# A change to a kernel

A Trainium2 kernel in raw Bass. Each change is traced through the code before it is run; then its result is given, and at the end why.

## The inputs

The reference program's inputs, by name, type and shape:

~~~text
x: float32 [16, 64, 256]
ctx_2048: float32 [16, 64, 256]
mask_BxS2_bk0: bool [16, 64]
L0_attn_Wq: float32 [256, 256]
L0_attn_Wk: float32 [256, 256]
L0_attn_Wv: float32 [256, 256]
L0_attn_Wo: float32 [256, 256]
L0_ffn_w_router: float32 [8, 256]
L0_ffn_wg: float32 [8, 640, 256]
L0_ffn_wu: float32 [8, 640, 256]
L0_ffn_wd: float32 [8, 256, 640]
L0_ffn_sg: float32 [2, 640, 256]
L0_ffn_su: float32 [2, 640, 256]
L0_ffn_sd: float32 [2, 256, 640]
L1_attn_Wq: float32 [256, 256]
L1_attn_Wk: float32 [256, 64]
L1_attn_Wv: float32 [256, 64]
L1_attn_Wo: float32 [256, 256]
L1_attn_lam: float32 [16]
L1_ffn_router_w: float32 [16, 256]
L1_ffn_expert_bias: float32 [16]
L1_ffn_gate_proj: float32 [16, 256, 224]
L1_ffn_up_proj: float32 [16, 256, 224]
L1_ffn_down_proj: float32 [16, 224, 256]
~~~

## The kernel

This version passes the check below. Parts that the changes do not touch are left out, as marked.

~~~python
from contextlib import ExitStack
import numpy as np
import concourse.bass as bass
from concourse import mybir
F32 = mybir.dt.float32
F32R = mybir.dt.float32r
BF16 = mybir.dt.bfloat16
U8 = mybir.dt.uint8
ALU = mybir.AluOpType
ACT = mybir.ActivationFunctionType
AX = mybir.AxisListType.X
P = 128
BATCH, SEQ, D = 16, 64, 256
# ... lines 14 to 16 left out
B2 = P // SEQ
HEADS, HD = 16, 16
PAIRS = HEADS // 2
CH = HEADS // C
KV = 4
JP = 2
EPS = 1e-5
# ... lines 24 to 29 left out
HALVES, HT = 2, TOKENS // 2
SHARED_CHUNKS = SHARED0 * I0 // P
# ... lines 32 to 37 left out
BLOCKS1 = FIXED1 + MORE1
# ... lines 39 to 59 left out
        self.eng, self.sem, self.per_round = eng, sem, per_round
    def start(self, i, n=0):
        self.base, self.n = i * self.per_round, n
    def done(self, ins):
        ins.then_inc(self.sem, 1)
        self.n += 1
    def wait(self):
        self.eng.wait_ge(self.sem, self.base + self.n)
    def end(self):
        assert self.n == self.per_round, (self.n, self.per_round)
def bc(ap, axis, n):
    ap = ap.unsqueeze(axis)
    shape = list(ap.shape)
    shape[axis] = n
    return ap.broadcast_to(shape)
def decoder_kernel(nc, x, consts, routing, w_attn0, ctx_rows, ctx_cols, ctx_lhs, blank_values, mask, w_shared0, w_routed0, w_attn1, lam, bias1, w_ffn1,
                   out, ctx_dram, blank_ctx, rows0_dram, y0_dram, rows1_dram, y1_dram):
    with ExitStack() as whole:
        X = whole.enter_context(nc.sbuf_tensor("X", [P, TILES, D], F32))
        K = whole.enter_context(nc.sbuf_tensor("K", [P, K_ALL], F32))
        KR = whole.enter_context(nc.sbuf_tensor("KR", [P, R_ALL], F32))
        ps = whole.enter_context(nc.psum_tensor("ps", [P, 8, 512], F32))
        dest0 = whole.enter_context(nc.sbuf_tensor("dest0", [P, TOP0, TILES], mybir.dt.int32))
        wk0 = whole.enter_context(nc.sbuf_tensor("wk0", [P, TOP0, TILES], F32))
        with nc.sbuf_tensor("XN", [P, TILES, D], F32) as XN, \
                nc.sbuf_tensor("xh", [P, C, TOKENS], F32R) as xh, \
                nc.sbuf_tensor("xl", [P, C, TOKENS], F32R) as xl, \
                nc.sbuf_tensor("logits0", [P, TILES, E0], F32) as logits0, ExitStack() as early:
# ... lines 88 to 106 left out
def attention0(nc, x, consts, routing, w_attn, ctx_rows, ctx_cols, mask, X, XN, xh, xl, K, KR, ps, logits, rows_dram,
# ... lines 108 to 110 left out
    with ctx:
        def sb(name, shape, dt=F32):
            return ctx.enter_context(nc.sbuf_tensor("a_" + name, shape, dt))
        def slots(name, shape, dt=F32):
            return [sb(f"{name}{s}", shape, dt) for s in range(2)]
        def sem(name):
            semaphores.append(nc.alloc_semaphore("a_" + name))
            return semaphores[-1]
# ... lines 119 to 121 left out
        half = sb("half", [P, 2])
# ... lines 123 to 130 left out
        stats = [slots(f"stats{k}", [P, 6]) for k in range(3)]
        mv = [slots(f"mv{k}", [P, 2]) for k in range(3)]
        veps = [slots(f"veps{k}", [P, 1]) for k in range(3)]
        rstd = [slots(f"rstd{k}", [P, 1]) for k in range(3)]
        shift_by = [slots(f"shift_by{k}", [P, 1]) for k in range(3)]
        xn = slots("xn", [P, D])
        xn1 = slots("xn1", [P, D])
        xT = slots("xT", [P, C, P])
# ... lines 139 to 144 left out
        mx = slots("mx", [P, HEADS])
# ... lines 146 to 171 left out
        var_ready = [sem(f"var_ready{k}") for k in range(3)]
        rstd_ready = [sem(f"rstd_ready{k}") for k in range(3)]
        xn_ready = [sem(f"xn_ready{k}") for k in range(3)]
# ... lines 175 to 184 left out
        scored = sem("scored")
        shifted = sem("shifted")
# ... lines 187 to 213 left out
        def bank(s, n):
# ... lines 215 to 218 left out
        def _(sp):
            sp.dma_start(K[:], consts).then_inc(k_loaded, 16)
            sp.dma_start(X[:, 0:2], x[:, 0:2]).then_inc(x_loaded[0], 16)
            sp.dma_start(W[:], w_attn).then_inc(w_loaded, 16)
            sp.dma_start(X[:, 2:TILES], x[:, 2:TILES]).then_inc(x_loaded[1], 16)
# ... lines 224 to 250 left out
        def _(pool):
            nc.gpsimd.memset(half[:], -0.5).then_inc(half_set, 1)
# ... lines 253 to 261 left out
            def rsqrt(t, k):
# ... lines 263 to 265 left out
                pool.wait_ge(var_ready[k], t + 1)
                step.done(nc.gpsimd.tensor_tensor(rstd[k][s][:], veps[k][s][:], half[:, 0:1], ALU.pow))
                step.wait()
                nc.gpsimd.tensor_scalar(shift_by[k][s][:], mv[k][s][:, 0:1], rstd[k][s][:], -1.0, ALU.mult, ALU.mult
                                        ).then_inc(rstd_ready[k], 1)
# ... lines 271 to 291 left out
        def _(dve):
# ... lines 293 to 295 left out
            def set_masks():
                nc.vector.tensor_copy(idb[:], ident)
                nc.vector.tensor_copy(causal[:], K[:, K_CAUSAL:K_CAUSAL + SEQ]).then_inc(causal_set, 1)
                dve.wait_ge(mask_loaded, 16 * (1 + B2))
# ... lines 300 to 304 left out
                dve.wait_ge(maskf_set, 1 + B2)
                nc.vector.tensor_scalar(maskneg[:], maskf[:], 1.0, -NEG, ALU.subtract, ALU.mult).then_inc(masks_set, 1)
            def normalise(t, k):
# ... lines 308 to 312 left out
                nc.vector.tensor_scalar(veps[k][s][:], mv[k][s][:, 1:2], EPS, None, ALU.add).then_inc(var_ready[k], 1)
# ... lines 314 to 334 left out
            def place_k(t, c):
# ... lines 336 to 340 left out
                nc.vector.tensor_tensor(
                    Kbd[s][:, c].rearrange("p b (h k) -> p b h k", h=CH), bc(kT[:, c], 2, CH),
                    bc(bc(K[:, K_H16:K_H16 + CH], 1, B2), 3, SEQ), ALU.mult).then_inc(k_placed, 1)
            def shift(t, c):
                if t is None:
                    return
                s, part = t % 2, slice(c * CH, (c + 1) * CH)
                dve.wait_ge(scored, t * C + c + 1)
                sc = bank(s, 1 + c).rearrange("p (h k) -> p h k", k=SEQ)
                step.done(nc.vector.tensor_reduce(mx[s][:, part], sc, AX, ALU.max))
                step.wait()
                nc.vector.tensor_tensor(e[s][:, part], sc, bc(mx[s][:, part], 2, SEQ), ALU.subtract).then_inc(shifted, 1)
# ... lines 353 to 360 left out
            def add_attention(t):
# ... lines 362 to 364 left out
                nc.vector.tensor_tensor(X[:, t, :], bank(t % 2, 0)[:, 0:D], X[:, t, :], ALU.add).then_inc(x_added, 1)
# ... lines 366 to 394 left out
            def low_part(t):
# ... lines 396 to 398 left out
                nc.vector.tensor_tensor(xl[:, :, bass.ds(t * P, P)], xT1[t % 2][:], xh[:, :, bass.ds(t * P, P)].bitcast(F32),
                                        ALU.subtract).then_inc(low_ready, 1)
# ... lines 401 to 418 left out
        def _(act):
            act.wait_ge(half_set, 1)
            nc.scalar.activation(spare[:], half[:], ACT.Exp)
            def apply_norm(t, k):
# ... lines 423 to 425 left out
                act.wait_ge(rstd_ready[k], t + 1)
                to = (xn[s][:], xn1[s][:], XN[:, t, :])[k]
                nc.scalar.activation(to, X[:, t, :], ACT.Identity, bias=shift_by[k][s][:], scale=rstd[k][s][:]).then_inc(xn_ready[k], 1)
            def keep_xT(t, k):
# ... lines 430 to 436 left out
                to = xT[s] if k == 0 else xT1[s]
                nc.scalar.copy(to[:], at.rearrange("p (c t) -> p c t", c=C)).then_inc(xT_ready[k], 1)
# ... lines 439 to 448 left out
            def keep_qT(t):
# ... lines 450 to 453 left out
                nc.scalar.copy(qT[s][:], bank(s, 0)[:, 0:D].rearrange("p (c t) -> p c t", c=C)).then_inc(qT_ready, 1)
            def exps(t, c):
# ... lines 456 to 458 left out
                act.wait_ge(shifted, t * C + c + 1)
                nc.scalar.activation(e[s][:, part], e[s][:, part], ACT.Exp, scale=float(HD) ** -0.5).then_inc(exp_ready, 1)
            def keep_pT(t, h):
# ... lines 462 to 465 left out
                nc.scalar.copy(PT[s][:, 4 * h:4 * h + 4, :], bank(s, h).rearrange("p (h q) -> p h q", h=4)).then_inc(pT_ready[h], 1)
            def keep_aT(t):
# ... lines 468 to 471 left out
                nc.scalar.copy(aT[s][:], bank(s, 2)[:, 0:D].rearrange("p (c t) -> p c t", c=C)).then_inc(aT_ready, 1)
            def x_exps(t):
# ... lines 474 to 477 left out
                nc.scalar.activation(xs[s][:], xs[s][:], ACT.Exp, bias=xm[s][:, 0:1], accum_out=xm[s][:, 1:2]).then_inc(x_exp_ready, 1)
# ... lines 479 to 515 left out
        def _(pe):
            def turn_xn(t, k):
# ... lines 518 to 520 left out
                pe.wait_ge(xn_ready[k], t + 1)
# ... lines 522 to 526 left out
                for c in range(C):
                    of = (xn[s], xn1[s], XN[:, t])[k][:, c * P:(c + 1) * P]
# ... lines 529 to 561 left out
            def score(t, c):
# ... lines 563 to 575 left out
                mm.then_inc(scored, 1)
# ... lines 577 to 642 left out
            pe.wait_ge(var_ready[0], 1)
            keep_busy(3)
            pe.wait_ge(rstd_ready[0], 1)
# ... lines 646 to 677 left out
def routed_experts(nc, tag, w_shared, w_routed, rows_dram, y_dram, X, XN, xh, xl, K, KR, ps, logits, dest, wk, raw, w_loaded,
# ... lines 679 to 681 left out
    UNITS = HALVES * SHARED_CHUNKS
# ... lines 683 to 696 left out
    with ctx:
        def sb(name, shape, dt=F32):
            return ctx.enter_context(nc.sbuf_tensor(f"{tag}_{name}", shape, dt))
        def sem(name):
            semaphores.append(nc.alloc_semaphore(f"{tag}_{name}"))
            return semaphores[-1]
# ... lines 703 to 717 left out
        after = sb("after", [P, BLOCKS0, E0])
# ... lines 719 to 736 left out
        xT = [sb(f"xT{n}", [P, C, P]) for n in range(2)]
# ... lines 738 to 847 left out
        def _(act):
# ... lines 849 to 866 left out
            nc.scalar.activation(scores[:], logits[:], ACT.Exp, scale=-1.0).then_inc(sig_ready, 1)
# ... lines 868 to 880 left out
            act.wait_ge(down_done, UNITS)
# ... lines 882 to 896 left out
        def _(dve):
            def split(j):
                dve.wait_ge(wh_ready, j + 1)
                nc.vector.tensor_tensor(wl[j % W_SLOTS][:], raw[j % W_SLOTS][:], wh[j % W_SLOTS][:].bitcast(F32),
                                        ALU.subtract).then_inc(wl_ready, 1)
            def low_h(u):
                dve.wait_ge(hh_ready, u + 1)
                nc.vector.tensor_tensor(hl[u % H_SLOTS][:], h[u % H_SLOTS][:], hh[u % H_SLOTS][:].bitcast(F32),
                                        ALU.subtract).then_inc(hl_ready, 1)
# ... lines 906 to 1013 left out
            def keep_x(b):
# ... lines 1015 to 1017 left out
                nc.vector.tensor_copy(xT[b % 2][:].rearrange("p c t -> p (c t)"), ps[:, 6 if b else 1, 0:D]).then_inc(x_kept, 1)
# ... lines 1019 to 1023 left out
            def low_ctx(n):
                dve.wait_ge(ctx_high, n + 1)
                part = slice(n * TILES // CTX_PARTS, (n + 1) * TILES // CTX_PARTS)
                nc.vector.tensor_tensor(craw[:, part].bitcast(F32R), craw[:, part], chigh[:, part].bitcast(F32),
                                        ALU.subtract).then_inc(ctx_low, 1)
# ... lines 1029 to 1038 left out
            dve.wait_ge(down_done, UNITS)
# ... lines 1040 to 1053 left out
            for t in range(TILES):
                dve.wait_ge(turned, t + 1)
                nc.vector.tensor_tensor(X[:, t, :], ps[:, t % 4, 0:D], X[:, t, :], ALU.add).then_inc(x_added, 1)
        @block.tensor
        def _(pe):
# ... lines 1059 to 1062 left out
            def gate_up(u):
                j, t = u // HALVES, u % HALVES
                w = j % W_SLOTS
                tok = slice(t * HT, (t + 1) * HT)
                if t == 0:
                    pe.wait_ge(wh_ready, j + 1)
                    pe.wait_ge(wl_ready, j + 1)
                if u >= 2:
                    pe.wait_ge(h_ready, u - 1)
                for n, done in ((0, gate_ready), (1, up_ready)):
                    for c in range(C):
                        at = slice((n * C + c) * P, (n * C + c + 1) * P)
                        mm = three(ps[:, 2 * (u % 2) + n, :], wh[w][:, at], wl[w][:, at], xh[:, c, tok], xl[:, c, tok],
                                   c == 0, c == C - 1)
                    mm.then_inc(done, 1)
# ... lines 1078 to 1099 left out
            def turn_x(b):
                pe.wait_ge(xs_loaded[b % X_SLOTS], 16 * (b // X_SLOTS + 1))
                if b == 0:
                    pe.wait_ge(h_ready, UNITS - 1)
# ... lines 1104 to 1138 left out
            for u in range(UNITS):
                gate_up(u)
# ... lines 1141 to 1148 left out
                if u == UNITS - 1:
# ... lines 1150 to 1152 left out
            for u in range(UNITS - LAG, UNITS - 1):
                down(u)
            routed_gate_up(0)
            down(UNITS - 1)
# ... lines 1157 to 1159 left out
            pe.wait_ge(h_ready, UNITS)
# ... lines 1161 to 1180 left out
def attention1(nc, w_attn, ctx_lhs, blank_ctx, blank_values, lam, bias, X, K, KR, ps, ctx_dram, y_dram, y_dest, wk, rows_dram, w_ffn, rw, yg, w_loaded, eb, rb, own, xs,
# ... lines 1182 to 1184 left out
    UNITS = B2 * JP
    BLK = 2 * KV
    SC = (HD // 2) ** -0.5
    XSC = 8.0 ** -0.5
# ... lines 1189 to 1193 left out
    FIRST, RETS, OUT = 3, 5, 7
# ... lines 1195 to 1200 left out
    with ctx:
        def sb(name, shape, dt=F32):
            return ctx.enter_context(nc.sbuf_tensor("b_" + name, shape, dt))
        def slots(name, shape, dt=F32):
            return [sb(f"{name}{s}", shape, dt) for s in range(2)]
        def sem(name):
            semaphores.append(nc.alloc_semaphore("b_" + name))
            return semaphores[-1]
# ... lines 1209 to 1212 left out
        half = sb("half", [P, 1])
        lamt = sb("lamt", [P, JP, KV])
# ... lines 1215 to 1227 left out
        row = slots("row", [P, ROW1])
# ... lines 1229 to 1238 left out
        after = sb("after", [P, MORE1, E1])
# ... lines 1240 to 1242 left out
        stats = [sb(f"stats{n}", [P, 6]) for n in range(3)]
        mv = [sb(f"mv{n}", [P, 2]) for n in range(3)]
        veps = [sb(f"veps{n}", [P, 1]) for n in range(3)]
        rstd = [sb(f"rstd{n}", [P, 1]) for n in range(3)]
        shift_by = [sb(f"shift_by{n}", [P, 1]) for n in range(3)]
        xn = slots("xn", [P, D])
        xq = sb("xq", [P, D])
        xq_hi = sb("xq_hi", [P, D], F32R)
        xq_lo = sb("xq_lo", [P, D], F32R)
        xT = slots("xT", [P, C, P])
        cT = sb("cT", [P, C, P])
        crossed = sb("crossed", [P, D])
        rot = slots("rot", [P, 320])
        qk = slots("qk", [P, 320])
# ... lines 1257 to 1265 stand in the diff
        PT = slots("PT", [P, UNITS, 2, P])
        aT = slots("aT", [P, C, P])
        Q = slots("Q", [KROWS, SB, D], F32R)
# ... lines 1269 to 1288 left out
        var_ready = [sem(f"var_ready{k}") for k in range(3)]
        rstd_ready = [sem(f"rstd_ready{k}") for k in range(3)]
        xn_ready = [sem(f"xn_ready{k}") for k in range(3)]
# ... lines 1292 to 1303 left out
        kT_turned = sem("kT_turned")
        qT_ready = sem("qT_ready")
# ... lines 1306 to 1311 stand in the diff
        relu_ready = sem("relu_ready")
        dsum_ready = sem("dsum_ready")
# ... lines 1314 to 1354 left out
        def _(sp):
            sp.dma_start(W[:], w_attn).then_inc(loaded, 16)
            sp.dma_start(biast[:], bc(bias, 0, P)).then_inc(loaded, 16)
# ... lines 1358 to 1390 left out
        def _(pool):
            step = Steps(pool, pool_step, 0)
            step.start(0)
            nc.gpsimd.memset(half[:], -0.5)
# ... lines 1395 to 1405 left out
            def rsqrt(t, k):
                if t is None:
# ... lines 1408 to 1416 stand in the diff
            def add_rope(t):
                if t is None:
# ... lines 1419 to 1422 left out
            def differences(t, b):
                if t is None:
                    return
                s, u = t % 2, slice(b * JP, (b + 1) * JP)
                pool.wait_ge(w_ready, t * B2 + b + 1)
                e4 = e[s][:, u].rearrange("p u g h k -> p (u g) h k")
# ... lines 1429 to 1434 stand in the diff
                if t is None:
                    return
                s, u = t % 2, slice(b * JP, (b + 1) * JP)
                pool.wait_ge(relu_ready, t * B2 + b + 1)
                pool.wait_ge(dsum_ready, t * B2 + b + 1)
                db = d[s][:, u].rearrange("p u g k -> p (u g) k")
                nc.gpsimd.tensor_tensor(db, db, bc(dsum[s][:, b * JP * KV:(b + 1) * JP * KV], 2, SEQ), ALU.mult).then_inc(probs_ready, 1)
            def scatter(t):
# ... lines 1443 to 1446 left out
                for k in range(TOP1):
                    pool.indirect_dma_start(rows_dram.rearrange("b p d -> (b p) d"),
                                            bass.IndirectOffsetOnAxis(ap=dest[t % 2][:, k:k + 1], axis=0), row[t % 2][:], None
# ... lines 1450 to 1477 left out
        def _(dve):
# ... lines 1479 to 1497 left out
            def add_rows(t):
                dve.wait_ge(gathered[t], 16 * TOP0)
                for k in range(TOP0):
                    ins = nc.vector.scalar_tensor_tensor(out=X[:, t, :], in0=yg[:, t, k, :], scalar=wk[:, k, t:t + 1], in1=X[:, t, :],
# ... lines 1502 to 1504 left out
                        step.wait()
                ins.then_inc(rows_added, 1)
# ... lines 1507 to 1515 stand in the diff
                    normalise(X[:, t, :], t % 2, 0)
            def rope(t):
# ... lines 1518 to 1522 left out
                nc.vector.tensor_tensor(qk[s][:].rearrange("p (h d) -> p h d", d=HD), src.rearrange("p (h d) -> p h d", d=HD),
                                        bc(K[:, K_COS1:K_COS1 + HD], 1, HEADS + KV), ALU.mult)
                q4 = src.rearrange("p (h e d) -> p h e d", e=2, d=HD // 2)
                sin = bc(K[:, K_SIN1:K_SIN1 + HD], 1, HEADS + KV).rearrange("p h (e d) -> p h e d", e=2)
                r4 = rot[s][:].rearrange("p (h e d) -> p h e d", e=2, d=HD // 2)
                nc.vector.tensor_tensor(r4, q4[:, :, ::-1, :], sin, ALU.mult).then_inc(rope_parts, 1)
            def place_k(t):
                if t is None:
                    return
# ... lines 1532 to 1548 stand in the diff
                s, u = t % 2, slice(b * JP, (b + 1) * JP)
                dve.wait_ge(exp_ready, t * B2 + b + 1)
                step.done(nc.vector.tensor_reduce(esum[s][:, u].rearrange("p u g h -> p (u g h)"),
                                                  e[s][:, u].rearrange("p u g h k -> p (u g h) k"), AX, ALU.add))
                step.wait()
                step.done(nc.vector.reciprocal(w[s][:, u], esum[s][:, u, :, 1]))
# ... lines 1555 to 1557 left out
                nc.vector.tensor_tensor(w[s][:, u], w[s][:, u], esum[s][:, u, :, 0], ALU.mult).then_inc(w_ready, 1)
            def diff_sums(t, b):
                if t is None:
                    return
                s = t % 2
                dve.wait_ge(relu_ready, t * B2 + b + 1)
                ds = dsum[s][:, b * JP * KV:(b + 1) * JP * KV]
# ... lines 1565 to 1572 stand in the diff
                if t is None:
                    return
                dve.wait_ge(attn_ready, t + 1)
# ... lines 1576 to 1587 stand in the diff
                s = t % 2
                dve.wait_ge(xq_high, t + 1)
                nc.vector.tensor_tensor(xq_lo[:], xq[:], xq_hi[:].bitcast(F32), ALU.subtract).then_inc(xq_low, 1)
            def maxima(t, k):
                if t is None:
                    return
                dve.wait_ge(s_ready, t * SU + 2 * k + 2)
                nc.vector.tensor_reduce(smax[t % 2][:, k // C, k % C, :], ps[:, FIRST:FIRST + 2, :].rearrange("p u (g n) -> p (u g) n", g=2),
                                        AX, ALU.max, negate=True).then_inc(s_max, 1)
            def add_cross(t):
# ... lines 1598 to 1600 left out
                step.done(nc.vector.reciprocal(rden[:], ps[:, OUT, D:2 * D]))
                step.wait()
                nc.vector.tensor_tensor(crossed[:], ps[:, OUT, 0:D], rden[:], ALU.mult).then_inc(read_cross, 1)
                dve.wait_ge(read_cross, t + 1)
                step.done(nc.vector.tensor_tensor(X[:, t, :], crossed[:], X[:, t, :], ALU.add))
                step.wait()
                normalise(X[:, t, :], 2, 2)
            def place(t):
# ... lines 1609 to 1613 left out
                with nc.allow_low_precision(reason="a sum of zeros and a single whole number"):
# ... lines 1615 to 1619 left out
            def take_logits(t):
# ... lines 1621 to 1624 left out
                nc.vector.tensor_tensor(lg[s][:], ps[:, OUT, 0:E1], biast[:], ALU.add).then_inc(logits_kept, 1)
                if 0 < t < TILES - 1:
                    dve.wait_ge(prefixed, t)
                    nc.vector.tensor_tensor(slot_at[1 - s][:], ps[:, OUT, D:D + E1], K[:, K_REG:K_REG + E1], ALU.add).then_inc(slots_read, 1)
# ... lines 1629 to 1635 left out
            def choose(t):
# ... lines 1637 to 1645 left out
                with nc.allow_low_precision(reason="a sum of zeros and at most a single one"):
# ... lines 1647 to 1649 left out
            def pick(t):
# ... lines 1651 to 1657 left out
                nc.vector.tensor_reduce(row[s][:, D:ROW1], spread[s][:].rearrange("p a e k -> p (a e) k"), AX, ALU.add).then_inc(row_ready, 1)
            def assign_blocks():
# ... lines 1660 to 1689 left out
                nc.vector.tensor_tensor(own[:, FIXED1:BLOCKS1], bc(ebf[:], 2, E1), bc(iota, 1, MORE1), ALU.is_equal)
                b_steps.end()
            for n in SPAN:
# ... lines 1693 to 1707 left out
                    take_slots(TILES - 2)
                maxima(b_, 3)
                add_cross(c_)
# ... lines 1711 to 1717 stand in the diff
                place_k(front(e_))
                if e_ == 0:
# ... lines 1720 to 1731 stand in the diff
                maxima(a_, 0)
                weights(e_, 1)
                if e_ == 0:
                    place_k(1)
                maxima(a_, 1)
                diff_sums(e_, 0)
                maxima(a_, 2)
# ... lines 1739 to 1742 left out
        def _(act):
            def apply_norm(t, k):
# ... lines 1745 to 1747 left out
                act.wait_ge(rstd_ready[k], t + 1)
                if k == 2 and t >= 2:
                    act.wait_ge(scattered[t % 2], 16 * TOP1 * (t // 2))
                to = row[t % 2][:, 0:D] if k == 2 else xn[t % 2][:]
                nc.scalar.activation(to, X[:, t, :], ACT.Identity, bias=shift_by[n][:], scale=rstd[n][:]).then_inc(xn_ready[k], 1)
            def keep_xT(t, k):
# ... lines 1754 to 1760 stand in the diff
                    return
                act.wait_ge(v_ready, t + 1)
                if t == 0:
                    act.wait_ge(vbd_cleared, 1)
                for h in range(2):
                    at = slice(h * SEQ, (h + 1) * SEQ)
                    src = ps[at, 2, 0:B2 * 2 * HD].rearrange("p (b g d) -> p b g d", b=B2, g=2)
# ... lines 1768 to 1771 left out
                    return
                act.wait_ge(qT_turned, t + 1)
                nc.scalar.copy(qT[t % 2][:].rearrange("p j h q -> p (j h q)"), ps[:, 0, 0:D]).then_inc(qT_ready, 1)
# ... lines 1775 to 1781 stand in the diff
                if t is None:
                    return
                act.wait_ge(diff_ready, t * B2 + b + 1)
                db = d[t % 2][:, b * JP:(b + 1) * JP].rearrange("p u g k -> p (u g k)")
# ... lines 1786 to 1807 left out
                for h in range(2):
                    ins = nc.scalar.copy(vt[:, :, h, :, 16 * h:16 * h + 8], vr[:, :, h])
                ins.then_inc(vt_ready, 1)
# ... lines 1811 to 1816 stand in the diff
                if t is None:
                    return
                act.wait_ge(q_spread, t + 1)
# ... lines 1820 to 1826 left out
            def x_exp(t, g):
# ... lines 1828 to 1832 left out
                nc.scalar.activation(PX[g % RING][:].rearrange("p c m -> p (c m)"), ps[:, RETS + G_TURN[g] % 2, :], ACT.Exp,
                                     scale=XSC).then_inc(turn_read, 1)
            def keep_ret(t):
# ... lines 1836 to 1838 left out
                nc.scalar.copy(ret[:], ps[:, OUT, :].rearrange("p (k m) -> p k m", k=2)).then_inc(ret_ready, 1)
            def exp_logits(t):
# ... lines 1841 to 1844 left out
                nc.scalar.activation(lexp[s][:], best[s][:, 0:TOP1], ACT.Exp, bias=lmax[s][:], accum_out=lsum[s][:]).then_inc(l_exp, 1)
# ... lines 1846 to 1892 left out
        def _(pe):
            def turn_xn(t, k):
                if t is None:
# ... lines 1896 to 1907 stand in the diff
            def project(t):
                if t is None:
                    return
                s = t % 2
                pe.wait_ge(xT_ready[0], t + 1)
                if t > 1:
                    pe.wait_ge(x_added, t)
                for c in range(C):
                    mm = nc.tensor.matmul(ps[:, 1, 0:320], xT[s][:, c, :], W[:, c, W_QK:W_QK + 320],
# ... lines 1917 to 1923 stand in the diff
                    for h in range(2):
                        rows = slice(h * SEQ, (h + 1) * SEQ)
                        for c in range(C):
                            wv = W[:, c, W_V:W_V + KV * HD].rearrange("p (n h d) -> p n h d", h=2, d=HD)[:, :, h, :]
                            dst = ps[rows, 2, b * 2 * HD:(b + 1) * 2 * HD].rearrange("p (n d) -> p n d", d=HD)
                            mm = nc.tensor.matmul(dst, xT[s][:, c, b * SEQ:(b + 1) * SEQ], wv, start=(c == 0), stop=(c == C - 1))
                mm.then_inc(v_ready, 1)
            def turn_qk(t):
                if t is None:
                    return
# ... lines 1934 to 1940 stand in the diff
                        mm = nc.tensor.matmul(ps[rows, 0, n * SEQ:(n + 1) * SEQ], qk[s][rows, n * SEQ:(n + 1) * SEQ], ident[rows, rows],
                                              start=True, stop=True, tile_position=(b * SEQ, b * SEQ))
                mm.then_inc(qT_turned, 1)
                for b in range(B2):
# ... lines 1945 to 1948 left out
            def score(t, j):
# ... lines 1950 to 1952 left out
                if j == 0:
# ... lines 1954 to 1956 left out
                        pe.wait_ge(x_added, 1)
                    pe.wait_ge(qT_ready, t + 1)
# ... lines 1959 to 1972 stand in the diff
            def turn_probs(t, b):
                if t is None:
                    return
                pe.wait_ge(probs_ready, t * B2 + b + 1)
                if t == 0:
                    pe.wait_ge(qT_ready if b else k_placed, 2)
                for n in range(4):
                    part = d[t % 2][:, b * JP + n // 2, 2 * (n % 2):2 * (n % 2) + 2].rearrange("p g k -> p (g k)")
                    mm = nc.tensor.transpose(ps[:, 1 - b, n * P:(n + 1) * P], part, ident)
                mm.then_inc(pT_turned[b], 1)
            def weigh_values(t):
# ... lines 1984 to 1986 left out
                for b in range(B2):
# ... lines 1988 to 1990 left out
                    for n in range(4):
                        j, g, r = n // 2, n % 2, 32 * n
                        dst = ps[r:r + 32, 2, 0:D].rearrange("p (h b q) -> p b h q", h=2, b=B2)[:, b]
                        mm = nc.tensor.matmul(dst, Vbd[s][:, b, g, :], PT[s][:, b * JP + j, g, :].rearrange("p (h q) -> p h q", h=2),
# ... lines 1995 to 2052 left out
            def weigh_ctx(t, n):
# ... lines 2054 to 2062 left out
                for c in range(C):
                    for g in range(n * GROUP, (n + 1) * GROUP):
# ... lines 2065 to 2068 left out
                        mm = nc.tensor.matmul(ps[r:r + 32, OUT, at:at + D], VT[s][:, c * SB + block_of, j, :], PX[g % RING][:, c, :],
# ... lines 2070 to 2072 left out
            def spread_ret(t):
# ... lines 2074 to 2078 left out
                for q in range(2):
                    for k in range(2):
                        mm = nc.tensor.matmul(ps[64 * k:64 * k + 64, OUT, q * D:(q + 1) * D], selr[:, q], ret[:, k],
# ... lines 2082 to 2090 left out
            def route(t):
# ... lines 2092 to 2094 left out
                if 0 < t < TILES - 1:
                    count_in_front(t - 1, ps[:, OUT, D:D + E1])
                for c in range(C):
                    mm = nc.tensor.matmul(ps[:, OUT, 0:E1], cT[:, c, :], W[:, c, W_R:W_R + E1],
                                          start=(c == 0), stop=(c == C - 1))
                mm.then_inc(logits_ready, 1)
            def keep_busy(n, bank=RETS):
                for _ in range(n):
                    nc.tensor.matmul(ps[:, bank, :].rearrange("p (h k) -> p h k", k=SEQ), idb[:], bc(causal[:], 1, BLK),
# ... lines 2104 to 2213 left out
def sparse_experts(nc, tag, w_dram, rows_dram, y_dram, X, K, KR, ps, rw, w_loaded, eb, rb, own, xs_first, x_loaded, out):
    ctx = ExitStack()
    semaphores = list(w_loaded) + list(x_loaded)
    FIRST, W_SLOTS, X_SLOTS, Y_SLOTS, A_SLOTS = W_SLOTS1 + LATE1, 12, 14, 8, 8
# ... lines 2218 to 2220 left out
    with ctx:
        def sb(name, shape, dt=F32):
            return ctx.enter_context(nc.sbuf_tensor(f"{tag}_{name}", shape, dt))
        def sem(name):
            semaphores.append(nc.alloc_semaphore(f"{tag}_{name}"))
            return semaphores[-1]
# ... lines 2227 to 2238 left out
        to = [sb(f"to{n}", [P, 1], mybir.dt.int32) for n in range(A_SLOTS)]
        ys = [sb(f"ys{n}", [P, D]) for n in range(Y_SLOTS)]
        nowhere = sb("nowhere", [P, BLOCKS1])
# ... lines 2242 to 2250 left out
        scored = sem("scored")
# ... lines 2252 to 2269 left out
        def down_bank(b):
            return ps[:, {BLOCKS1 - 2: (b - 1) % 4, BLOCKS1 - 1: (b - 1) % 4}.get(b, 7), 0:D]
        @block.sync
        def _(sp):
# ... lines 2274 to 2297 left out
            for b in range(W_SLOTS, BLOCKS1):
                if b + X_SLOTS - W_SLOTS < BLOCKS1:
                    load_rows(b + X_SLOTS - W_SLOTS)
                load_weights(b)
            for n in range(Y_SLOTS):
                sp.wait_ge(y_sent[n], 16 * ((BLOCKS1 + Y_SLOTS - 1 - n) // Y_SLOTS))
# ... lines 2304 to 2306 left out
            for t in range(TILES):
                sp.wait_ge(x_added, t + 1)
                sp.dma_start(out[:, t, :], X[:, t, :]).then_inc(stored, 16)
            sp.wait_ge(stored, 16 * TILES)
        @block.gpsimd
        def _(pool):
# ... lines 2313 to 2315 left out
            for b in range(BLOCKS1):
                pool.wait_ge(to_ready, b + 1)
                pool.wait_ge(y_kept, b + 1)
                pool.indirect_dma_start(y_dram, bass.IndirectOffsetOnAxis(ap=to[b % A_SLOTS][:, 0:1], axis=0), ys[b % Y_SLOTS][:], None
                                        ).then_inc(y_sent[b % Y_SLOTS], 16)
        @block.scalar
        def _(act):
# ... lines 2323 to 2327 left out
            def high_w(b):
                act.wait_ge(w_loaded[b % W_SLOTS], 16 * (b // W_SLOTS + 1))
                if b >= H_SLOTS:
                    act.wait_ge(scored, b - H_SLOTS + 1)
                nc.scalar.copy(wh[b % H_SLOTS][:], rw[b % W_SLOTS][:, 0:DN]).then_inc(wh_ready, 1)
            def high_x(b):
                act.wait_ge(x_turned, b + 1)
                if b >= 2:
                    act.wait_ge(scored, b - 1)
                nc.scalar.copy(xh[b % 2][:].rearrange("p c t -> p (c t)"), ps[:, 6, 0:D]).then_inc(xh_ready, 1)
            def keep_y(b):
# ... lines 2339 to 2342 left out
                nc.scalar.activation(ys[b % Y_SLOTS][:], down_bank(b), ACT.Copy, scale=pick[b % A_SLOTS][:, 0:1]).then_inc(y_kept, 1)
            high_w(0)
            high_x(0)
# ... lines 2346 to 2357 stand in the diff
                    high_w(b + H_SLOTS)
                if b >= 2:
                    keep_y(b - 2)
            keep_hT(BLOCKS1 - 1)
            for b in range(BLOCKS1 - 2, BLOCKS1):
                keep_y(b)
        @block.vector
        def _(dve):
            def low_x(b):
                dve.wait_ge(xh_ready, b + 1)
                nc.vector.tensor_tensor(xl[b % 2][:].rearrange("p c t -> p (c t)"), ps[:, 6, 0:D],
                                        xh[b % 2][:].rearrange("p c t -> p (c t)").bitcast(F32), ALU.subtract).then_inc(x_kept, 1)
            def low_w(b):
                dve.wait_ge(wh_ready, b + 1)
                nc.vector.tensor_tensor(wl[b % 2][:], rw[b % W_SLOTS][:, 0:DN], wh[b % H_SLOTS][:].bitcast(F32),
                                        ALU.subtract).then_inc(wl_ready, 1)
# ... lines 2374 to 2381 left out
            def address(b):
# ... lines 2383 to 2385 left out
                nc.vector.tensor_tensor(to[b % A_SLOTS][:], pick[b % A_SLOTS][:, 1:2], nowhere[:, b:b + 1], ALU.min).then_inc(to_ready, 1)
            nc.vector.tensor_scalar(nowhere[:], KR[:, R_BLK:R_BLK + BLOCKS1], float(P), K[:, K_PAD:K_PAD + 1], ALU.mult,
                                    ALU.add).then_inc(nowhere_set, 1)
            dve.wait_ge(nowhere_set, 1)
            dve.wait_ge(h_set, 1)
            low_w(0)
# ... lines 2392 to 2403 stand in the diff
                address(b)
            for t in range(TILES):
# ... lines 2406 to 2408 left out
                nc.vector.tensor_tensor(X[:, t, :], X[:, t, :], yk[t][:, 2], ALU.add).then_inc(whole_sum, 1)
                dve.wait_ge(whole_sum, t + 1)
                dve.wait_ge(pair_sum, t + 1)
                nc.vector.tensor_tensor(X[:, t, :], ps[:, t, 0:D], X[:, t, :], ALU.add).then_inc(x_added, 1)
        @block.tensor
        def _(pe):
# ... lines 2415 to 2421 left out
            def gate_up(b):
                pe.wait_ge(wl_ready, b + 1)
                pe.wait_ge(x_kept, b + 1)
                if b >= 4:
                    pe.wait_ge(h_ready, b - 3)
                for c in range(C):
                    at = slice(c * GU, (c + 1) * GU)
                    nc.tensor.matmul(ps[:, b % 4, 0:GU], xh[b % 2][:, c, :], wh[b % H_SLOTS][:, at], start=(c == 0), stop=False)
                    nc.tensor.matmul(ps[:, b % 4, 0:GU], xh[b % 2][:, c, :], wl[b % 2][:, at], start=False, stop=False)
                    mm = nc.tensor.matmul(ps[:, b % 4, 0:GU], xl[b % 2][:, c, :], wh[b % H_SLOTS][:, at], start=False, stop=(c == C - 1))
                mm.then_inc(scored, 1)
# ... lines 2433 to 2439 left out
            def down(b):
                pe.wait_ge(h_kept, b + 1)
                if 1 <= b < BLOCKS1 - 2:
# ... lines 2443 to 2448 left out
                for _ in range(n):
                    nc.tensor.transpose(ps[:, 6, 0:P], ident, ident)
# ... lines 2451 to 2459 stand in the diff
                    down(b - 2)
            turn_h(BLOCKS1 - 1)
            for b in range(BLOCKS1 - 2, BLOCKS1):
                down(b)
            keep_busy(24)
            pe.wait_ge(y_kept, BLOCKS1)
            for n in range(Y_SLOTS):
                pe.wait_ge(y_sent[n], 16 * ((BLOCKS1 + Y_SLOTS - 1 - n) // Y_SLOTS))
# ... lines 2468 to 2508 left out
def kernel(x, ctx_2048, mask_BxS2_bk0, L0_attn_Wq, L0_attn_Wk, L0_attn_Wv, L0_attn_Wo, L0_ffn_w_router, L0_ffn_wg,
# ... lines 2510 to 2534 left out
    wq1 = a["L1_attn_Wq"].reshape(D, KV, 2 * JP, HD).transpose(0, 2, 1, 3).reshape(D, D)
    wo1 = a["L1_attn_Wo"].reshape(2, 2, JP, 2, HD, D).transpose(3, 2, 0, 1, 4, 5).reshape(D, D)
# ... lines 2537 to 2540 left out
    arrays = {
# ... lines 2542 to 2549 left out
        "mask": a["mask_BxS2_bk0"].view(np.int32).reshape(TILES, B2, SEQ // 4).transpose(1, 0, 2),
# ... lines 2551 to 2553 left out
        "lam": a["L1_attn_lam"].reshape(KV, JP, 2).transpose(2, 1, 0),
# ... lines 2555 to 2566 left out
    y1 = nc.dram_tensor("y1", (TOP1 * TOKENS + BLOCKS1 * P, D), F32).ap()
# ... lines 2568 to 2570 left out
~~~

## The check

Each version is built for the chip and then run in the instruction-level simulator with its race detector on. The run must end, and the outputs must be finite and agree with the reference within bounds. A version can fail by a data race, a semaphore race, a deadlock, NaN or inf, wrong values, a read of memory that it has not written, or a refusal by the build. The simulator fills memory that was never written with NaN and refuses most reads of bytes that still belong to an earlier tile.

## Change 1, to the kernel above

~~~diff
--- before.py
+++ after.py
@@ -1257,9 +1257,10 @@
         qT = slots("qT", [P, JP, 2, SEQ])
         Kbd = slots("Kbd", [P, BLK, SEQ])
         Vbd = slots("Vbd", [P, B2, 2, 2 * HD])
-        mx = slots("mx", [P, UNITS * BLK])
+        mx = slots("mx", [P, UNITS, BLK])
         e = slots("e", [P, UNITS, KV, 2, SEQ])
         esum = slots("esum", [P, UNITS, KV, 2])
+        least = slots("least", [P, UNITS, KV])
         w = slots("w", [P, UNITS, KV])
         d = slots("d", [P, UNITS, KV, SEQ])
         dsum = slots("dsum", [P, UNITS * KV])
@@ -1306,6 +1307,7 @@
         k_placed = sem("k_placed")
         scored = sem("scored")
         shifted = sem("shifted")
+        least_ready = sem("least_ready")
         exp_ready = sem("exp_ready")
         w_ready = sem("w_ready")
         diff_ready = sem("diff_ready")
@@ -1408,9 +1410,8 @@
                     return
                 n = 2 if k == 2 else t % 2
                 pool.wait_ge(var_ready[k], t + 1)
-                if k == 1:
-                    nc.gpsimd.tensor_tensor(rstd[n][:], veps[n][:], half[:], ALU.pow).then_inc(rstd_ready[k], 1)
-                    return
+                step.done(nc.gpsimd.tensor_scalar(veps[n][:], mv[n][:, 1:2], EPS, None, ALU.add))
+                step.wait()
                 step.done(nc.gpsimd.tensor_tensor(rstd[n][:], veps[n][:], half[:], ALU.pow))
                 step.wait()
                 nc.gpsimd.tensor_scalar(shift_by[n][:], mv[n][:, 0:1], rstd[n][:], -1.0, ALU.mult, ALU.mult).then_inc(rstd_ready[k], 1)
@@ -1429,6 +1430,7 @@
                 wb = bc(w[s][:, u].rearrange("p u g -> p (u g)"), 2, SEQ)
                 step.done(nc.gpsimd.tensor_tensor(e4[:, :, 1], e4[:, :, 1], wb, ALU.mult))
                 step.wait()
+                nc.gpsimd.tensor_scalar(least[s][:, u], esum[s][:, u, :, 0], 1e-6, None, ALU.mult).then_inc(least_ready, 1)
                 nc.gpsimd.tensor_tensor(d[s][:, u].rearrange("p u g k -> p (u g) k"), e4[:, :, 0], e4[:, :, 1],
                                         ALU.subtract).then_inc(diff_ready, 1)
             def normalise_diff(t, b):
@@ -1507,9 +1509,7 @@
             def normalise(x, n, k):
                 step.done(nc.vector.bn_stats(stats[n][:], x))
                 step.wait()
-                step.done(nc.vector.bn_aggr(mv[n][:], stats[n][:]))
-                step.wait()
-                nc.vector.tensor_scalar(veps[n][:], mv[n][:, 1:2], EPS, None, ALU.add).then_inc(var_ready[k], 1)
+                nc.vector.bn_aggr(mv[n][:], stats[n][:]).then_inc(var_ready[k], 1)
             def take(t):
                 if t is not None:
                     dve.wait_ge(rows_added, t + 1)
@@ -1532,17 +1532,17 @@
                 dve.wait_ge(kT_turned, t + 1)
                 nc.vector.tensor_tensor(Kbd[t % 2][:], bc(ps[:, 1, 0:SEQ], 1, BLK), bc(K[:, K_B8:K_B8 + BLK], 2, SEQ),
                                         ALU.mult).then_inc(k_placed, 1)
-            def shift(t, k):
-                if t is None:
-                    return
-                s, u = t % 2, k % B2 * JP + k // B2
-                dve.wait_ge(scored, t * UNITS + k + 1)
-                sc = ps[:, k % 3, :].rearrange("p (h k) -> p h k", k=SEQ)
-                m = mx[s][:, u * BLK:(u + 1) * BLK]
+            def shift(t, j):
+                if t is None:
+                    return
+                s = t % 2
+                dve.wait_ge(scored, t * UNITS + (j + 1) * B2)
+                sc = ps[:, j:j + B2, :].rearrange("p b (h k) -> p b h k", k=SEQ)
+                m = mx[s][:, j::JP]
                 step.done(nc.vector.tensor_reduce(m, sc, AX, ALU.max))
                 step.wait()
-                eu = e[s][:, u].rearrange("p g h k -> p (g h) k")
-                nc.vector.tensor_tensor(eu, sc, bc(m, 2, SEQ), ALU.subtract).then_inc(shifted, 1)
+                nc.vector.tensor_tensor(e[s][:, j::JP].rearrange("p u g h k -> p u (g h) k"), sc, bc(m, 3, SEQ), ALU.subtract
+                                        ).then_inc(shifted, 1)
             def weights(t, b):
                 if t is None:
                     return
@@ -1565,8 +1565,8 @@
                 step.done(nc.vector.tensor_reduce(ds, d[s][:, b * JP:(b + 1) * JP].rearrange("p u g k -> p (u g) k"), AX, ALU.add))
                 step.wait()
                 ds3 = ds.rearrange("p (u g) -> p u g", u=JP)
-                step.done(nc.vector.scalar_tensor_tensor(out=ds3, in0=esum[s][:, b * JP:(b + 1) * JP, :, 0], scalar=1e-6, in1=ds3,
-                                                         op0=ALU.mult, op1=ALU.add))
+                dve.wait_ge(least_ready, t * B2 + b + 1)
+                step.done(nc.vector.tensor_tensor(ds3, least[s][:, b * JP:(b + 1) * JP], ds3, ALU.add))
                 step.wait()
                 nc.vector.reciprocal(ds, ds).then_inc(dsum_ready, 1)
             def add_attention(t):
@@ -1576,12 +1576,6 @@
                 nc.vector.tensor_tensor(X[:, t, :], ps[:, 1, 0:D], X[:, t, :], ALU.add).then_inc(x_added, 1)
                 dve.wait_ge(x_added, t + 1)
                 normalise(X[:, t, :], t % 2, 1)
-            def query_rows(t):
-                if t is None:
-                    return
-                s = t % 2
-                dve.wait_ge(rstd_ready[1], t + 1)
-                nc.vector.tensor_scalar(xq[:], X[:, t, :], mv[s][:, 0:1], rstd[s][:], ALU.subtract, ALU.mult).then_inc(xn_ready[1], 1)
             def query_low(t):
                 if t is None:
                     return
@@ -1711,7 +1705,6 @@
                 add_attention(a_)
                 maxima(b_, 4)
                 rope(front(e_))
-                query_rows(a_)
                 maxima(b_, 5)
                 take_logits(c_)
                 query_low(a_)
@@ -1720,12 +1713,10 @@
                     add_rows(1)
                     take(1)
                 maxima(b_, 6)
+                shift(e_, 0)
                 choose(c_)
-                shift(e_, 0)
+                maxima(b_, 7)
                 shift(e_, 1)
-                maxima(b_, 7)
-                shift(e_, 2)
-                shift(e_, 3)
                 if e_ == 0:
                     rope(1)
                 weights(e_, 0)
@@ -1754,7 +1745,7 @@
                 if t is None:
                     return
                 act.wait_ge(xn_turned[k], t + 1)
-                to, bank = (xT[t % 2], int(t == 1)) if k == 0 else (cT, OUT)
+                to, bank = (xT[t % 2], 0) if k == 0 else (cT, OUT)
                 nc.scalar.copy(to[:], ps[:, bank, 0:D].rearrange("p (c t) -> p c t", c=C)).then_inc(xT_ready[k], 1)
             def place_v(t):
                 if t is None:
@@ -1775,7 +1766,7 @@
             def exps(t, b):
                 if t is None:
                     return
-                act.wait_ge(shifted, t * UNITS + b + 3)
+                act.wait_ge(shifted, (t + 1) * JP)
                 eb = e[t % 2][:, b * JP:(b + 1) * JP].rearrange("p u g h k -> p (u g h k)")
                 nc.scalar.activation(eb, eb, ACT.Exp, scale=SC).then_inc(exp_ready, 1)
             def relu(t, b):
@@ -1811,6 +1802,8 @@
             def query_high(t):
                 if t is None:
                     return
+                act.wait_ge(rstd_ready[1], t + 1)
+                nc.scalar.activation(xq[:], X[:, t, :], ACT.Identity, bias=shift_by[t % 2][:], scale=rstd[t % 2][:]).then_inc(xn_ready[1], 1)
                 act.wait_ge(xn_ready[1], t + 1)
                 nc.scalar.copy(xq_hi[:], xq[:]).then_inc(xq_high, 1)
             def keep_q(t):
@@ -1896,12 +1889,12 @@
                     return
                 pe.wait_ge(xn_ready[k], t + 1)
                 if k == 0 and t == 1:
-                    pe.wait_ge(shifted, 2)
+                    pe.wait_ge(shifted, 1)
                 elif k == 0:
                     pe.wait_ge(pT_ready[1], t)
                 else:
                     pe.wait_ge(read_cross, t + 1)
-                of, bank = (xn[t % 2], int(t == 1)) if k == 0 else (row[t % 2], OUT)
+                of, bank = (xn[t % 2], 0) if k == 0 else (row[t % 2], OUT)
                 for c in range(C):
                     mm = nc.tensor.transpose(ps[:, bank, c * P:(c + 1) * P], of[:, c * P:(c + 1) * P], ident)
                 mm.then_inc(xn_turned[k], 1)
@@ -1917,7 +1910,7 @@
                                           start=(c == 0), stop=(c == C - 1))
                 mm.then_inc(qk_ready, 1)
                 if t == 1:
-                    pe.wait_ge(shifted, 3)
+                    pe.wait_ge(shifted, JP)
                 if t > 1:
                     pe.wait_ge(aT_ready, t)
                 for b in range(B2):
@@ -1934,7 +1927,7 @@
                 s = t % 2
                 pe.wait_ge(rope_ready, t + 1)
                 if t == 1:
-                    pe.wait_ge(shifted, UNITS)
+                    pe.wait_ge(shifted, JP)
                 for n in range(2 * JP):
                     for b in range(B2):
                         rows = slice(b * SEQ, (b + 1) * SEQ)
@@ -1959,14 +1952,14 @@
                     pe.wait_ge(k_placed, t + 1)
                 else:
                     pe.wait_ge(v_placed, t + 1)
-                    pe.wait_ge(shifted, t * UNITS + 1)
+                    pe.wait_ge(shifted, t * JP + 1)
                 for b in range(B2):
-                    bank = ps[:, (j * B2 + b) % 3, :]
+                    bank = ps[:, j + b, :]
                     nc.tensor.matmul(bank.rearrange("p (h k) -> p h k", k=SEQ), idb[:], bc(causal[:], 1, BLK),
                                      start=True, stop=False)
                 for b in range(B2):
                     rows = slice(b * SEQ, (b + 1) * SEQ)
-                    bank = ps[:, (j * B2 + b) % 3, :]
+                    bank = ps[:, j + b, :]
                     nc.tensor.matmul(bank, qT[s][rows, j].rearrange("p h q -> p (h q)"),
                                      Kbd[s][rows].rearrange("p h k -> p (h k)"), start=False, stop=True,
                                      tile_position=(b * SEQ, 0)).then_inc(scored, 1)
@@ -2346,12 +2339,12 @@
             high_w(1)
             high_w(2)
             for b in range(BLOCKS1):
+                if b + 1 < BLOCKS1:
+                    high_x(b + 1)
                 act.wait_ge(scored, b + 1)
                 if b >= 2:
                     act.wait_ge(h_ready, b - 1)
                 nc.scalar.activation(gate[b % 2][:], ps[:, b % 4, 0:I1], ACT.Silu).then_inc(silu, 1)
-                if b + 1 < BLOCKS1:
-                    high_x(b + 1)
                 if b >= 1:
                     keep_hT(b - 1)
                 if b + H_SLOTS < BLOCKS1:
@@ -2392,12 +2385,12 @@
             low_x(0)
             low_w(1)
             for b in range(BLOCKS1):
+                if b + 1 < BLOCKS1:
+                    low_x(b + 1)
                 dve.wait_ge(silu, b + 1)
                 if b >= 2:
                     dve.wait_ge(h_turned, b - 1)
                 nc.vector.tensor_tensor(h[b % 2][:, 0:I1], gate[b % 2][:], ps[:, b % 4, I1:GU], ALU.mult).then_inc(h_ready, 1)
-                if b + 1 < BLOCKS1:
-                    low_x(b + 1)
                 if b + 2 < BLOCKS1:
                     low_w(b + 2)
                 pick_own(b)
@@ -2451,9 +2444,9 @@
             keep_busy(1)
             turn_x(0)
             for b in range(BLOCKS1):
-                gate_up(b)
                 if b + 1 < BLOCKS1:
                     turn_x(b + 1)
+                gate_up(b)
                 if b >= 1:
                     turn_h(b - 1)
                 if b >= 2:
~~~

### Trace

**1. Hunks, in order.**
- `mx` becomes `[P, UNITS, BLK]`; `least` slots and semaphore `least_ready` are new.
- Pool `rsqrt` now computes `veps` from `mv`, and for k = 1 also writes `shift_by`.
- Pool `differences` writes `least` from `esum`.
- DVE `normalise` ends at `bn_aggr`, which increments `var_ready`.
- DVE `shift(t, j)` handles two PSUM banks `j:j+B2` and increments `shifted` JP = 2 times per t, not 4.
- `diff_sums` adds `least`; `query_rows` goes, and the loop calls change.
- ACT `keep_xT` uses bank 0 for k = 0; `exps` waits for `(t + 1) * JP`; `query_high` writes `xq`.
- PE `turn_xn` uses bank 0 with `shifted` 1 at t = 1; `project` and `turn_qk` wait for JP; `score` uses banks j + b.
- `sparse_experts`: `high_x`, `low_x` and `turn_x` for b+1 move before the work of block b.

**2. `rsqrt` on Pool: are `mv` and `veps` ordered?** Pool waits `var_ready[k]`, now incremented by `bn_aggr` itself, the producer of `mv`. The new write of `veps[n]` is followed by `step.done` and `step.wait()`, then `pow`, again waited, then `shift_by`. `Steps(pool, pool_step, 0)` has per_round 0, so base stays 0 and n simply counts the added instruction. All operands are SBUF `[P, 1]`, legal on Pool.

The removed DVE step left no printed DVE reader of `veps`. For k = 1 Pool reads `mv[t % 2]`, rewritten at the earliest by `take(t + 2)`. `query_low(t)` on DVE waits `xq_high`, which follows `rstd_ready[1]`, incremented by the Pool instruction that reads `mv` last. That chain orders the reuse where `take(t + 2)` comes after `query_low(t)`; the loop's other `take` call is left out.

**3. `least`: written before read, and safe to reuse?** `esum` is complete before DVE's reciprocal (`step.wait()`), so before `w_ready`, which `differences` awaits. Shapes: `least[s][:, u]` and `esum[s][:, u, :, 0]` are both `[P, 2, 4]`. `diff_sums` waits `least_ready` at `t * B2 + b + 1`: 1, 2, then 3, 4, matching one increment per call. The write at t+2 on Pool follows `normalise_diff(t, b)`, which waits `dsum_ready`, raised after the DVE read. Growth is 2 × 64 bytes per partition. The arithmetic is still 1e-6·esum + ds.

**4. `query_high` writing `xq` on ACT: can it overwrite a value DVE still reads?** For t, ACT waits `rstd_ready[1]` ≥ t+1, which follows `bn_aggr` for t on DVE, queued after `query_low(t-1)`. The Trainium skill's VectorE page says the next op starts once the pipe empties, and the queue is strict FIFO. The old `query_rows` sat behind the same order. The new activation increments `xn_ready[1]`, and `act.wait_ge(xn_ready[1], t + 1)` precedes the copy, so the same-engine read is waited for. `rstd` and `shift_by` of slot t % 2 are final at `rstd_ready[1]`.

**5. `shift` shapes and counts.** `mx[s][:, j::JP]` selects units j and j+2, which are b·JP + j for b = 0, 1: `[P, 2, 8]`. `sc` is `[P, 2, 8, 64]`, and the rearranged `e[s][:, j::JP]` is `[P, 2, 8, 64]`. That is three free dims, as attention0's `place_k` uses in a `tensor_tensor`. Only one tensor input is PSUM. `scored` rises twice per `score`: t = 0, j = 0 waits 2, j = 1 waits 4; t = 1 waits 6 and 8. `exps(0, b)` waits 2, after both shifts.

**6. `score` banks.** j = 0 writes banks 0 and 1, j = 1 writes banks 1 and 2. Bank 1 is used twice, so `score(t, 1)` must follow `shift(t, 0)`: `pe.wait_ge(shifted, t * JP + 1)` closes that; bank 2 has `v_placed`. After `score(0, 1)`, bank 1 holds scores for j = 1, b = 0 until `shift(0, 1)` has read them, that is, until `shifted` is 2. In the old mapping bank 1 held only unit 1, free at `shifted` 2, and the later units were in banks 2 and 0.

**7. Who next writes bank 1 at t = 1?** `turn_xn(1, 0)` now writes bank 0 after `shifted` ≥ 1, when `shift(0, 0)` has read bank 0. That one is sound. Then `project(1)`:
`pe.wait_ge(xT_ready[0], t + 1)`, no `x_added` wait because t > 1 is false, then `nc.tensor.matmul(ps[:, 1, 0:320], ...)`. Only afterwards comes `pe.wait_ge(shifted, JP)`, ahead of the V matmuls into bank 2.

Before the change, `turn_xn(1)` waited for `shifted` 2, exactly the release of bank 1. That wait is now 1, and bank 1 is released only at 2.

Can `project(1)` stand before `score(0, 1)` on PE? No: its wait for `shifted` 2 needs `shift(0, 1)`, which needs `score(0, 1)`, so PE would be stuck. It therefore comes after, while `shift(0, 1)` may be reading banks 1 and 2.

**8. Does `xT_ready[0]` ≥ 2 imply `shifted` 2?** Its chain is `take(1)` on DVE, Pool `rsqrt`, ACT `apply_norm`, PE `turn_xn(1)` (`shifted` ≥ 1), ACT `keep_xT(1)`. On DVE `take(1)` precedes `shift(e_, 0)`, and `choose` and `maxima(b_, 7)` stand between the two shifts. Nothing printed in the chain includes `shift(0, 1)`.

The one remaining closer would be ACT running `exps(0, 0)` ahead of `keep_xT(1)`; the ACT call order is left out. The passing code's separate wait for 3 in `project` (3 also being what `exps(0, 0)` awaited) would have been needless under that order, which suggests `keep_xT(1)` comes first. By the printed lines, a TensorE write and a VectorE read of bank 1 have no order. The Trainium skill's PSUM page calls this a collision, whatever the columns.

**9. `turn_qk(1)`.** It waits for `shifted` JP, already met in `project`; it writes bank 0, free since shift 0. It does not help the earlier write.

**10. `sparse_experts`.** PE runs `turn_x(1)` before `gate_up(0)`. ACT's `high_x(1)` needs `x_turned` 2, and DVE's `low_x(1)` needs `xh_ready` 2: neither needs `gate_up(0)`, so no cycle appears. For a middle b, `high_x(b + 1)` waits `scored` ≥ b, so `gate_up(b - 1)` has left `xh[(b + 1) % 2]`; `low_x` inherits that through `xh_ready`. At the last b, the guard skips all three. `turn_x`'s own waits on bank 6 are left out.

**11. Weighing.** The Pool, `least`, `xq` and block-order moves close on printed lines, apart from the unseen `take` call and `turn_x` waits noted, and the left-out order of the Pool calls, on which the reuse of `least` rests. The open place is bank 1 at t = 1: `project(1)` may write it while `shift(0, 1)` reads it, unless an unseen ACT order intervenes. The forecast is a data race on PSUM bank 1, with corrupted scores a consequence of the same fault.

Verdict before the run: it fails with a data race (chance of passing: 33 in 100).

### Result

The version failed with a data race.

~~~text
PsumBankConflict: PSUM bank conflict (core 0): PE WRITE(ps) and the earlier DVE READ(ps) both use PSUM bank 1, partitions 0-31, and nothing orders them: the earlier instruction is DVE instruction #477 and engine PE is only synchronized with DVE instructions through #476.
Prior Instruction I-5630 : DVE TensorReduce wait:S[b_scored]>=4 out=[dt.float32@b_mx0_set+8:[[32, 128], [16, 2], [1, 8]]] in=[dt.float32@ps_set+512:[[4096, 128], [64, 16], [1, 64]]] op=AluOpType.max axis=AxisListType.X  update:S[b_dve_step]++1
Current Instruction I-7395 :  PE Matmult wait:S[b_xT_ready]>=2 out=[dt.float32@ps_set+512:[[4096, 128], [1, 320]]] in=[dt.float32@b_W_set:[[1312, 128], [1, 320]], dt.float32@b_xT1_set:[[256, 128], [1, 128]]] start_tensor_calc=True stop_tensor_calc=False tile_size=(128, 128) tile_position=(0, 0) 
~~~

## Trying a fix

Step 7 found this. PE instruction I-7395, at `b_xT_ready` >= 2, is the first QK matmul of `project(1)`; DVE instruction I-5630, at `b_scored` >= 4, is the reduction in `shift(0, 1)`. The bank 1 write needs `shifted` >= JP first.

~~~diff
--- before.py
+++ after.py
@@ -1904,4 +1904,6 @@
                 s = t % 2
                 pe.wait_ge(xT_ready[0], t + 1)
+                if t == 1:
+                    pe.wait_ge(shifted, JP)
                 if t > 1:
                     pe.wait_ge(x_added, t)
@@ -1910,6 +1912,4 @@
                                           start=(c == 0), stop=(c == C - 1))
                 mm.then_inc(qk_ready, 1)
-                if t == 1:
-                    pe.wait_ge(shifted, JP)
                 if t > 1:
                     pe.wait_ge(aT_ready, t)
~~~

With the wait moved ahead of both matmul groups, `shifted` 2 follows the last reads of banks 1 and 2. `shift(0, 1)` needs only the four scores already issued and stands before `rope(1)`, so no cycle appears. Later tiles keep `x_added`. A second fault may be hidden: the left-out body of `turn_x` may lack a wait for bank 6 now that it precedes `gate_up`, and the slot reuse through the left-out `take` call is unseen. A pass is still the likelier outcome. Chance of passing: 77 in 100.

The patched version passed the check.

The run confirms that the pair is ordered; it was not run on a chip. The patch cures the fault: `shifted` 2 follows the last DVE read of bank 1, and the QK matmuls needed exactly that. They give up only their overlap with `shift(0, 1)`. The worry over `turn_x` was a guess at left-out lines; no race showed there, though no run tested that hunk alone. No other printed place needs mending.

## Why change 1 failed

Before the change, `turn_xn(1)` waited for the count that released bank 1, and `project(1)` inherited it.

The deciding rule is the PSUM page's: two engines on one bank and quadrant at once raise `PSUM_COLLISION`, and the colliding read mostly returns wrong data. If the two overlap in time on a chip, the run ends with that error; the matmul can also overwrite unread scores.

The trace in hindsight. The forecast was right. Step 7 decided it, and step 6 gave the bank's release at 2.

Step 4 is false in part: "the next op starts once the pipe empties". The VectorE page adds that a next op which is not held starts earlier. The strict FIFO it also cites stands on the TensorE and PSUM pages.

Step 9 is false where it calls bank 0 "free since shift 0": `turn_xn(1)` now fills that bank after `shift(0, 0)`, and it is free again only once `keep_xT(1)` has read it, which `project(1)` awaits through `xT_ready[0]`. It also names bank 0 alone, although `place_k` reads the turned keys from `ps[:, 1, 0:SEQ]`, so the left-out end of `turn_qk` likely writes bank 1, behind the same wait for `shifted` JP.

Step 8 left the ACT order open and leaned on a guess from the passing code's waits. The message settles it: no chain brings PE past DVE #476. The unseen second `take` call (step 2) and the waits of `turn_x` on bank 6 (step 10) were left open; the patched version runs both unchanged, so the simulator accepts them.

To carry over. When scores are moved to other PSUM banks and one shared semaphore's counts are renumbered, list for each bank the last read and its count, then check that the next writer is held to that count before its first write, by a wait of its own or through a chain, above all where an earlier wait that covered it was lowered.
